# A change to a kernel

A Trainium2 kernel in raw Bass. Each change is traced through the code before it is run; then its result is given, and at the end why.

## The inputs

From the reference program:

~~~python
kernel_name = 'mk_sandwich_d1_jaxref_r4_72d827'
_drawn_inputs = setup_inputs
def setup_inputs(seed: int=0):
    np.random.seed(seed)
    _w = jnp.asarray
    def _L0_attn_setup():
        import jax, jax.numpy as jnp
        import numpy as np
        D_MODEL = 256
        NUM_HEADS = 16
        D_H = D_MODEL // NUM_HEADS
        BATCH, SEQ = (4, 512)
        key = jax.random.key(seed)
        kx, kq, kk, kv, ko = jax.random.split(key, 5)
        sigma = (2.0 / (D_MODEL + D_MODEL)) ** 0.5
        def trunc(k):
            return jax.random.truncated_normal(k, -3.0, 3.0, (D_MODEL, D_MODEL), dtype=jnp.float32) * sigma
        return {'x': jax.random.normal(kx, (BATCH, SEQ, D_MODEL), dtype=jnp.float32), 'Wq': trunc(kq), 'Wk': trunc(kk), 'Wv': trunc(kv), 'Wo': trunc(ko)}
    _L0_attn_in = _L0_attn_setup()
    def _L0_ffn_setup():
        import jax, jax.numpy as jnp
        import numpy as np
        ALPHA = 1.702
        LIMIT = 7.0
        TOP_K = 2
        key = jax.random.key(seed)
        ks = jax.random.split(key, 4)
        B, S, H, E, I = (2, 256, 256, 8, 512)
        return {'hidden_states': jax.random.normal(ks[0], (B, S, H), jnp.float32), 'router_weight': jax.random.normal(ks[1], (E, H), jnp.float32), 'router_bias': jnp.zeros((E,), jnp.float32), 'gate_up_proj': jax.random.normal(ks[2], (E, H, 2 * I), jnp.float32) * 0.02, 'gate_up_bias': jnp.zeros((E, 2 * I), jnp.float32), 'down_proj': jax.random.normal(ks[3], (E, I, H), jnp.float32) * 0.02, 'down_bias': jnp.zeros((E, H), jnp.float32)}
    _L0_ffn_in = _L0_ffn_setup()
    _d = {'L0_attn_x': _L0_attn_in['x'], 'L0_attn_Wq': _L0_attn_in['Wq'], 'L0_attn_Wk': _L0_attn_in['Wk'], 'L0_attn_Wv': _L0_attn_in['Wv'], 'L0_attn_Wo': _L0_attn_in['Wo'], 'L0_ffn_router_weight': _L0_ffn_in['router_weight'], 'L0_ffn_router_bias': _L0_ffn_in['router_bias'], 'L0_ffn_gate_up_proj': _L0_ffn_in['gate_up_proj'], 'L0_ffn_gate_up_bias': _L0_ffn_in['gate_up_bias'], 'L0_ffn_down_proj': _L0_ffn_in['down_proj'], 'L0_ffn_down_bias': _L0_ffn_in['down_bias']}
    _x0 = _d['L0_attn_x']
    _d['L0_attn_x'] = jax.random.normal(jax.random.fold_in(jax.random.key(seed), 1), (8, 1024, 256), dtype=_x0.dtype)
    del _x0
    return _d
def setup_inputs(seed=0):
    import zlib
    import numpy as np
    out = dict(_drawn_inputs(seed))
    spreads = {'L0_ffn_router_bias': (0.0, 0.486),
     'L0_ffn_gate_up_bias': (0.0, 0.1),
     'L0_ffn_down_bias': (0.0, 0.1)}
    factors = {}
    for name, (base, spread) in spreads.items():
        noise = np.random.default_rng([zlib.crc32(name.encode()), seed]).standard_normal(out[name].shape)
        drawn = base * np.exp(spread * noise) if base else spread * noise
        out[name] = jnp.asarray(drawn.astype(out[name].dtype))
    for name, factor in factors.items():
        out[name] = (out[name] * factor).astype(out[name].dtype)
    return out
~~~

## The kernel

This version passes the check below. Parts that the changes do not touch are left out, as marked.

~~~python
from contextlib import ExitStack
import concourse.bass as bass
from concourse import mybir
ALU = mybir.AluOpType
ACT = mybir.ActivationFunctionType
AX = mybir.AxisListType
F32 = mybir.dt.float32
BF16 = mybir.dt.bfloat16
I32 = mybir.dt.int32
U32 = mybir.dt.uint32
P = 128
QUAD = 32
B, S, D = 8, 1024, 256
T = B * S
H, DH = 16, 16
KT = D // P
HALF = 512
# ... lines 18 to 31 left out
TILES = T * TOPK // P + E
# ... lines 33 to 56 left out
def due(starts, offset, slot):
    return [n for n, start in enumerate(starts) if start + offset == slot]
def attention_layer(nc, x, wq_t, wk_t, wv_t, wo_t, router_t, router_bias, qk_parts, v_aug, o_t, rden, x1, xs, acc, consts, ident_b, after,
                    kept, expert_weights, w_dn_in, biases_in):
    HEADS, QUADS = B * H, B * H // 4
    SETS, AHEAD = 3, 6
    MAXC = [(i, k0, min(HALF, (i + 1) * P - k0)) for i in range(SB) for k0 in range(0, (i + 1) * P, HALF)]
    EXPC = [(j, q0 := max(j * P, bank * HALF), (bank + 1) * HALF - q0)
            for bank in range(2) for j in range(SB) if j * P < (bank + 1) * HALF]
    NM, NE = len(MAXC), len(EXPC)
    FIRST = sum(q0 < HALF for j, q0, w in EXPC)
    RS, RE, RP, RJ = 3, 3, 16, 4
    ROWS_AT, HIGH_AT = 7, 3
    LOWEST = -3.0e38
    DIAGONAL = [c for c, (j, q0, w) in enumerate(EXPC) if q0 == j * P]
    ND = len(DIAGONAL)
    PAIRS, PER = T // 256, 4
    WIDE = 2 * P
# ... lines 75 to 81 stand in the diff
    GROUPS = [range(PER * b, PER * b + PER) for b in range(B - 1)] + [range(LATE, LATE + 2), range(LATE + 2, PAIRS)]
# ... lines 83 to 97 stand in the diff
    with ExitStack() as ctx:
        def sb(name, shape, dt=F32):
            return ctx.enter_context(nc.sbuf_tensor(name, shape, dt))
        def sem(name):
            return ctx.enter_context(nc.semaphore(name))
        space, w_dn, b_dn, b_gu, gate_up_bias, down, down_bias = expert_weights
        w_qk = space[:, 0:1024].rearrange("p (k n) -> p k n", k=KT)
        w_v = space[:, 1024:1536].rearrange("p (k n) -> p k n", k=KT)
        ax = space[:, 1536:2560].rearrange("p (u c d) -> p u c d", u=2, c=2)
        xn = space[:, 2560:3072].rearrange("p (c d) -> p c d", c=2)
        xn_t = space[:, 3072:4096].rearrange("p (u k t) -> p u k t", u=2, k=KT)
# ... lines 109 to 129 left out
        w_o = sb("w_o", [P, KT, D])
        w_r = sb("w_r", [P, KT, E])
        bias_r = sb("bias_r", [P, E])
        o_in = sb("o_in", [P, 2, KT, WIDE])
        den = sb("den", [P, 2, H * WIDE // P])
        rd_in = sb("rd_in", [P, 2, KT, WIDE])
# ... lines 136 to 138 left out
        h = sb("c_h", [P, 2, 2 * PER, ROW])
        h_t = sb("h_t", [P, KT, WIDE])
# ... lines 141 to 146 left out
        logits = sb("logits", [P, 2, 2 * PER, E])
        top = sb("top", [P, 2, 2 * PER, E])
        top_at = sb("top_at", [P, 2, 2 * PER, E], U32)
        diff = sb("diff", [P, 2 * PER, E])
        ex = sb("ex", [P, 2 * PER, E])
        total = sb("total", [P, 2 * PER])
# ... lines 153 to 170 left out
        ps_s = ctx.enter_context(nc.psum_tensor("ps_s", [P, RS, HALF], F32))
        ps_e = ctx.enter_context(nc.psum_tensor("ps_e", [P, RE, HALF], F32))
        ps_o = ctx.enter_context(nc.psum_tensor("ps_o", [P, HALF], F32))
        ps_w = ctx.enter_context(nc.psum_tensor("ps_w", [P, HALF], F32))
# ... lines 175 to 185 left out
        a_xn, a_tps, a_xt, a_qk, a_p1, a_r1, a_p2, a_p3, a_v, a_vout = (sem("a_" + n) for n in (
# ... lines 187 to 192 left out
        c_den, c_on, c_w, c_raw, c_st, c_agg, c_varred, c_negated, c_rooted, c_shifted = (sem("c_" + n) for n in (
            "den", "on", "w", "raw", "st", "agg", "var", "neg", "root", "shift"))
        c_yn, c_x1, c_hn, c_tps, c_ht, c_r, c_lg, c_top, c_ix = (sem("c_" + n) for n in (
            "yn", "x1", "hn", "tps", "ht", "r", "lg", "top", "ix"))
# ... lines 197 to 205 left out
        o_v = o_t.rearrange("(b t q) (s z d) (j c) -> b j t z q s d c", b=B, t=KT, s=4, z=2, c=WIDE)[:, :, :, 0]
        den_v = o_t.rearrange("(b q) (s r) (j c n) -> b j r q s c n", b=B, s=4, j=PER, n=H * WIDE // P)[:, :, DH]
        def w_view(bank):
            return bank.rearrange("p (c d) -> p c d", c=2)
        def ring_of(g):
            b, first = GROUPS[g][0] // PER, GROUPS[g][0] % PER * 2
            return b % 2, first, len(GROUPS[g]) * 2
        def scatters_before(b):
            return sum(2 * PER * TOPK for e in range(b % 2, b, 2))
        block = ctx.enter_context(nc.Block())
        @block.sync
        def _(sp):
# ... lines 218 to 231 left out
            for j, w in enumerate((wq_t, wk_t)):
# ... lines 233 to 241 left out
            for g in SLOTS:
                quad, c = divmod(g, NE)
                for a in due(A_AT, 9, g):
                    u, b, j = a % 2, a // PER, a % PER
                    sp.wait_ge(a_p3, 2 * a + 2)
                    for m in range(4):
                        sp.dma_start(qk_parts[b, m // 2, m % 2, :, :, j * WIDE:(j + 1) * WIDE].rearrange("z p t -> p z t"),
                                     parts[:, u, :, m]).then_inc(qk_out[u], 16)
# ... lines 250 to 256 stand in the diff
                if g == BEGIN:
                    for u in range(2):
                        sp.wait_ge(qk_out[u], EARLY // 2 * Q_STORES * 16)
                        sp.wait_ge(v_out[u], EARLY // 2 * 16)
# ... lines 261 to 264 left out
                for r in due(C_AT, -6, g):
                    u, b, j = r % 2, r // PER, r % PER
                    sp.wait_ge(c_den, r + 1)
                    sp.dma_start(rden[r].rearrange("h (c t) -> (h c) t", c=P // H), den[:, u]).then_inc(rd_out[u], 16)
                for r in due(C_AT, -5, g):
# ... lines 270 to 273 left out
                    for t in range(KT):
                        sp.dma_start(rd_in[:, u, t], rden[r, t * 8:(t + 1) * 8].unsqueeze(1).broadcast_to([8, DH, WIDE])).then_inc(rd_loads[u], 16)
                    if r >= 2:
                        sp.wait_ge(c_x1, r - 1)
                    sp.dma_start(cx[:, u], x_v[r]).then_inc(cx_in[u], 16)
                if 0 < quad and quad + 2 < QUADS and c == 0:
                    for u in range(2):
                        sp.wait_ge(qk_out[u], ((quad + 2) // 4 + 1) * PER // 2 * Q_STORES * 16)
                    sp.wait_ge(e_done, quad * NE * 4)
                    load_heads(quad + 2)
                if 0 <= quad < QUADS and c == 6:
                    sp.wait_ge(o_copied, 2 * quad + 1)
                    sp.dma_start(o_t[quad, :, 0:HALF], ot[:, 0]).then_inc(o_out[0], 16)
                if 0 < quad <= QUADS and c == 2:
                    sp.wait_ge(o_copied, 2 * quad)
                    sp.dma_start(o_t[quad - 1, :, HALF:S], ot[:, 1]).then_inc(o_out[1], 16)
                    if quad + 2 < QUADS:
                        for u in range(2):
                            sp.wait_ge(v_out[u], ((quad + 2) // 4 + 1) * PER // 2 * 16)
# ... lines 293 to 296 left out
                for r in due(C_AT, -8, g):
                    u, b, j = r % 2, r // PER, r % PER
# ... lines 299 to 302 left out
                    if r >= 2:
                        sp.wait_ge(c_w, r - 1)
                    for t in range(KT):
                        sp.dma_start(o_in[:, u, t], o_v[b, j, t]).then_inc(o_loads[u], 16)
                for r in due(C_AT, 9, g):
                    sp.wait_ge(c_x1, r + 1)
                    sp.dma_start(x1_v[r], x1_sb[:, r % 2]).then_inc(x1_out[r % 2], 16)
                if g == NE * 27:
                    for u in range(2):
                        sp.wait_ge(qk_out[u], PAIRS // 2 * Q_STORES * 16)
                        sp.wait_ge(v_out[u], PAIRS // 2 * 16)
                    sp.wait_ge(a_v, PAIRS)
# ... lines 315 to 325 left out
            for u in range(2):
                sp.wait_ge(x1_out[u], PAIRS // 2 * 16)
                sp.wait_ge(o_out[u], QUADS * 16)
# ... lines 329 to 331 left out
        def _(pool):
# ... lines 333 to 342 left out
            for g in SLOTS:
                if 0 <= g < NE * QUADS and g % NE in DIAGONAL:
                    quad, c = divmod(g, NE)
# ... lines 346 to 350 left out
                head, part = divmod(g - BEGIN, HEAD_SLOTS)
# ... lines 352 to 355 left out
                if part == 2 and 1 <= head <= HEADS:
                    n = head - 1
                    slot = n % (SETS * 4)
                    pool.wait_ge(rows_sb, n + 1)
                    pool.dma_start(qs[ROWS:ROWS_M, slot], mrow[:]).then_inc(rows_in, 16)
                for a in pairs_due(-4, -14, g):
# ... lines 362 to 371 left out
                    pool.tensor_tensor(a_shift[:, u], a_minus[:, u], a_rstd[:, u], ALU.mult).then_inc(a_shifted, 1)
                for r in due(C_AT, -3, g):
                    u = r % 2
# ... lines 375 to 382 stand in the diff
                            pool.wait_ge(c_yn if k == 0 else c_hn, r - 1)
                        pool.tensor_tensor(c_var[:, k, u], c_mv[:, k, u, :, 1], consts["eps"][:, 0:2], ALU.add).then_inc(c_varred, 1)
                        pool.tensor_tensor(c_minus[:, k, u], c_mv[:, k, u, :, 0], consts["minus"][:, 0:2], ALU.mult).then_inc(c_negated, 1)
                        pool.wait_ge(c_varred, n + 1)
                        pool.tensor_tensor(c_rstd[:, k, u], c_var[:, k, u], consts["power"][:, 0:2], ALU.pow).then_inc(c_rooted, 1)
# ... lines 388 to 394 stand in the diff
                    if r >= 2:
# ... lines 396 to 404 stand in the diff
                    half, first, tiles = ring_of(n)
                    if k == 0:
                        pool.wait_ge(g_slots, n + 1)
                    pool.indirect_dma_start(out=xs, out_offset=bass.IndirectOffsetOnAxis(slot_i[:, half, first * TOPK + k:first * TOPK + k + 1], 0),
                                            in_=h[:, half, first + k // TOPK], in_offset=None).then_inc(scattered[half], 16)
        @block.vector
        def _(dve):
            dve.memset(vout, 1.0).then_inc(v_ones, 1)
            for sel in sels.values():
# ... lines 414 to 417 left out
            def maximum(m):
# ... lines 419 to 423 left out
                if k0 + w == (i + 1) * P:
                    if m >= RJ:
                        dve.wait_ge(s_cmax, m - RJ + 1)
                    dve.tensor_tensor_reduce(summed[:, m % RJ, 0:w], ps_s[:, m % RS, 0:w], after[:, HALF - w:HALF], 1.0, LOWEST,
                                             ALU.add, ALU.max, dst).then_inc(s_cmax, 1)
                else:
                    dve.reduce_max(dst, ps_s[:, m % RS, 0:w], AX.X).then_inc(s_cmax, 1)
# ... lines 431 to 438 left out
            def remainder(a, m):
                u, n = a % 2, 2 * a + m
                bank = ps_s[:, m] if a < EARLY else ps_w[:]
                dve.wait_ge(a_p1, n + 1)
                if n >= 2:
                    dve.wait_ge(a_p3, n - 1)
                dve.tensor_tensor(rest[:, m], bank.rearrange("p (w t) -> p w t", w=2), parts[:, u, 0, 2 * m:2 * m + 2],
                                  ALU.subtract).then_inc(a_r1, 1)
            def choose(n, q):
                half, first, tiles = ring_of(n)
                rows = slice(first, first + tiles)
                mine = h[:, half, rows]
                if q == 0:
                    dve.wait_ge(c_ix, GROUPS[n][-1] + 1)
                    if n >= 1:
                        dve.wait_ge(g_ex, n)
                    dve.tensor_tensor(diff[:, 0:tiles], top[:, half, rows], top[:, half, rows, 0:1].broadcast_to([P, tiles, E]),
                                      ALU.subtract).then_inc(g_ex_in, 1)
                    dve.tensor_copy(at_f[:, 0:tiles], top_at[:, half, rows, 0:TOPK]).then_inc(g_at, 1)
                elif q == 1:
                    dve.wait_ge(g_at, n + 1)
                    if n >= 1:
                        dve.wait_ge(g_prod, n)
                    for k in range(TOPK):
                        last = dve.tensor_tensor(hot[:, 0:tiles, k], iota_e.unsqueeze(1).broadcast_to([P, tiles, E]),
                                                 at_f[:, 0:tiles, k:k + 1].broadcast_to([P, tiles, E]), ALU.is_equal)
                    last.then_inc(g_hot, 1)
                elif q == 2:
                    dve.wait_ge(g_hot, n + 1)
                    dve.tensor_tensor(sels[tiles][:, 0:tiles], hot[:, 0:tiles, 0], hot[:, 0:tiles, 1], ALU.add).then_inc(g_sel, 1)
            def place(n, q):
                half, first, tiles = ring_of(n)
                rows = slice(first, first + tiles)
                mine = h[:, half, rows]
                b = GROUPS[n][0] // PER
                if q == 0:
# ... lines 475 to 477 left out
                    dve.tensor_tensor(pos[:, 0:tiles], ps_w[:, 0:tiles * E].rearrange("p (c e) -> p c e", e=E),
                                      base.unsqueeze(1).broadcast_to([P, tiles, E]), ALU.add).then_inc(g_pos, 1)
                    dve.wait_ge(g_pos, n + 1)
                    dve.tensor_tensor(base, base, ps_w[:, tiles * E:(tiles + 1) * E], ALU.add).then_inc(g_base, 1)
# ... lines 482 to 492 left out
                elif q == 3:
                    dve.tensor_copy(mine[:, :, D + 2:D + 4], at_f[:, 0:tiles])
                    dve.tensor_scalar(mine[:, :, D + 4], consts["place"][:, first:first + tiles], float(b * S), None, ALU.add)
# ... lines 496 to 499 left out
                    dve.tensor_copy(slot_i[:, half, first * TOPK:(first + tiles) * TOPK], slot_f[:, 0:tiles * TOPK]).then_inc(g_slots, 1)
            for g in SLOTS:
                for s in range(4):
                    m = (g - BEGIN) * 4 + s
# ... lines 504 to 506 left out
                        maximum(m)
                    if s == 0:
                        for r in due(C_AT, -6, g):
# ... lines 510 to 522 stand in the diff
                                dve.wait_ge(a_agg, a)
# ... lines 524 to 529 stand in the diff
                                dve.wait_ge(c_agg, MOMENTS.index((r - 1, 0)) + 1)
# ... lines 531 to 568 stand in the diff
                            dve.wait_ge(a_st, a + 1)
                            if a >= 2:
                                dve.wait_ge(a_shifted, a - 1)
# ... lines 572 to 579 stand in the diff
                                    dve.wait_ge(c_shifted, MOMENTS.index((r - 2, k)) + 1)
# ... lines 581 to 591 stand in the diff
            mark.on(dve.tensor_tensor(count[:], base, consts["region"], ALU.subtract))
            mark.wait(dve)
            mark.on(dve.tensor_tensor(above[:], count[:].unsqueeze(2).broadcast_to([P, E, T // P]),
# ... lines 595 to 604 left out
            dve.wait_ge(pv_done, QUADS * NE)
# ... lines 606 to 617 left out
        def _(act):
            act.preload_act_table(ACT.Exp)
            act.wait_ge(v_ones, 1)
            def exponential(g, s):
                quad, c = divmod(g, NE)
# ... lines 623 to 627 left out
                act.activation(pw[:, n % RP, 0:w], ps_e[:, n % RE, 0:w], ACT.Exp, scale=SCALE).then_inc(e_done, 1)
            def high(n):
# ... lines 630 to 632 left out
                act.activation(mpart[:, 0], rmax[:, n % 2], ACT.Copy).then_inc(s_mhi, 1)
            def head_out(quad, k):
                act.wait_ge(pv_done, quad * NE + (FIRST if k == 0 else NE))
                if quad >= 1:
                    act.wait_ge(o_out[k], quad * 16)
                act.activation(ot[:, k], ps_o[:], ACT.Copy).then_inc(o_copied, 1)
            def first_part(a, m):
                u, n = a % 2, 2 * a + m
                bank = ps_s[:, m] if a < EARLY else ps_w[:]
                act.wait_ge(a_qk, n + 1)
                if m == 0 and a >= 2:
                    act.wait_ge(qk_out[u], a // 2 * Q_STORES * 16)
                act.activation(parts[:, u, 0, 2 * m:2 * m + 2], bank.rearrange("p (w t) -> p w t", w=2), ACT.Copy).then_inc(a_p1, 1)
            def second_part(a, m):
                u, n = a % 2, 2 * a + m
                act.wait_ge(a_r1, n + 1)
                act.activation(parts[:, u, 1, 2 * m:2 * m + 2], rest[:, m], ACT.Copy).then_inc(a_p2, 1)
            for g in SLOTS:
                quad, c = divmod(g, NE)
                for s in range(4):
                    if 0 <= g + 1 < NE * QUADS:
                        exponential(g + 1, s)
                    head, m = divmod((g - BEGIN) * 4 + s, NM)
                    if m == HIGH_AT and 1 <= head <= HEADS:
                        high(head - 1)
                    if s == 1:
                        if 0 <= quad < QUADS and c == FIRST + 1:
                            head_out(quad, 0)
                        if 0 < quad <= QUADS and c == 1:
                            head_out(quad - 1, 1)
                    if s == 2:
                        for a in due(A_AT, 0, g):
                            act.wait_ge(a_tps, a + 1)
                            if a >= 2:
# ... lines 667 to 681 stand in the diff
                                act.wait_ge(v_out[u], a // 2 * 16)
                            bank = ps_s[:, 2] if a < EARLY else ps_w[:]
                            for t in range(2):
# ... lines 685 to 691 stand in the diff
                                act.wait_ge(a_tps, a)
                            for t in range(2):
# ... lines 694 to 713 stand in the diff
                                act.wait_ge(scattered[b % 2], scatters_before(b) * 16)
                            for t in range(2):
# ... lines 716 to 733 stand in the diff
            def bank_free():
                if used:
                    pe.wait_ge(*used[-1])
            def max_scores(m):
                head, c = divmod(m, NM)
                i, k0, w = MAXC[c]
                slot = head % (SETS * 4)
# ... lines 741 to 746 left out
                pe.matmul(ps_s[:, m % RS, 0:w], qs[0:ROWS, slot, i * P:(i + 1) * P], ks[0:ROWS, slot, k0:k0 + w],
# ... lines 748 to 752 left out
            def exp_scores(g, s):
                quad, c = divmod(g, NE)
                slot = quad % SETS * 4 + s
# ... lines 756 to 761 left out
                pe.matmul(ps_e[:, n % RE, 0:w], ks[0:ROWS_M, slot, j * P:(j + 1) * P], qs[0:ROWS_M, slot, q0:q0 + w],
                          start=True, stop=True).then_inc(e_scores, 1)
            def weigh(g):
                quad, c = divmod(g, NE)
                u = quad % SETS
                j, q0, w = EXPC[c]
                if c == 0:
                    pe.wait_ge(v_loads[u], (quad // SETS + 1) * 16)
                if c in (0, FIRST) and g > 0:
                    pe.wait_ge(o_copied, 2 * quad + (c == FIRST))
                if c in DIAGONAL:
                    pe.wait_ge(cut_done, quad * ND + DIAGONAL.index(c) + 1)
                else:
                    pe.wait_ge(e_done, g * 4 + 4)
                at = q0 % HALF
                for s in range(4):
                    last = pe.matmul(ps_o[s * QUAD:(s + 1) * QUAD, at:at + w], vs[:, u, j, s], pw[:, (g * 4 + s) % RP, 0:w],
                                     start=(j == 0), stop=(c + 1 in (FIRST, NE)))
                last.then_inc(pv_done, 1)
            def turn_over(a):
                bank = ps_e[:, 0] if a < EARLY else ps_w
                if a >= EARLY:
                    bank_free()
                    used.append((a_xt, a + 1))
                pe.wait_ge(a_xn, a + 1)
                for k in range(KT):
                    for t in range(2):
                        last = pe.transpose(bank[:, k * WIDE + t * P:k * WIDE + (t + 1) * P], xn[:, t, k * P:(k + 1) * P], consts["ident"])
                last.then_inc(a_tps, 1)
            def q_or_k(a, m, steps):
                u, n = a % 2, 2 * a + m
                bank = ps_s[:, m] if a < EARLY else ps_w
                if steps[0] == 0:
                    if m == 0:
                        pe.wait_ge(a_xt, a + 1)
                    if n == 0:
                        pe.wait_ge(qkv_w_in, 48)
                    if a >= EARLY:
                        bank_free()
                        used.append((a_r1, n + 1))
                    elif a >= 1:
                        pe.wait_ge(a_r1, n - 1)
                for step in steps:
                    w, k = divmod(step, KT)
                    last = pe.matmul(bank[:, w * WIDE:(w + 1) * WIDE], w_qk[:, k, (2 * m + w) * P:(2 * m + w + 1) * P], xn_t[:, u, k],
                                     start=(k == 0), stop=(k == KT - 1))
                if steps[-1] == 3:
                    last.then_inc(a_qk, 1)
            def values(a, t):
                bank = ps_s[:, 2] if a < EARLY else ps_w
                if t == 0:
                    if a >= EARLY:
                        bank_free()
                        used.append((a_vout, a + 1))
                    elif a >= 1:
                        pe.wait_ge(a_vout, a)
                for k in range(KT):
                    last = pe.matmul(bank[:, t * D:(t + 1) * D], xn_t[:, a % 2, k, t * P:(t + 1) * P], w_v[:, k],
                                     start=(k == 0), stop=(k == KT - 1))
                if t == 1:
                    last.then_inc(a_v, 1)
            def project(r, t):
                u = r % 2
                if t == 1:
                    bank = ps_w if r < LATE else ps_s[:, u]
                elif r < LATE:
                    bank = ps_w
                    bank_free()
                    used.append((c_raw, r + 1))
                else:
                    bank = ps_s[:, u]
                    if r == LATE:
                        pe.wait_ge(s_cmax, HEADS * NM)
                    elif r >= LATE + 2:
                        pe.wait_ge(c_raw, r - 1)
                if r == 0 and t == 0:
                    pe.wait_ge(c_weights_in, 48)
                if t == 0:
                    pe.wait_ge(c_on, r + 1)
                for k in range(KT):
                    last = pe.matmul(bank[:, t * D:(t + 1) * D], o_in[:, u, k, t * P:(t + 1) * P], w_o[:, k],
                                     start=(k == 0), stop=(k == KT - 1))
                if t == 1:
                    last.then_inc(c_w, 1)
            def turn_rows(r):
                if r < LATE:
                    bank = ps_w
                    bank_free()
                    used.append((c_ht, r + 1))
                else:
                    bank = ps_e[:, r % 2]
                    if r == LATE:
                        pe.wait_ge(e_done, NE * QUADS * 4)
                    elif r >= LATE + 2:
                        pe.wait_ge(c_ht, r - 1)
                pe.wait_ge(c_hn, r + 1)
                b, t0 = r // PER, r % PER * 2
                for k in range(KT):
                    for t in range(2):
                        last = pe.transpose(bank[:, k * WIDE + t * P:k * WIDE + (t + 1) * P],
                                            h[:, b % 2, t0 + t, k * P:(k + 1) * P], consts["ident"])
                last.then_inc(c_tps, 1)
            def route(r, t):
                if t == 0:
                    pe.wait_ge(c_ht, r + 1)
                    bank_free()
                    used.append((c_lg, r + 1))
                for k in range(KT):
                    last = pe.matmul(ps_w[:, t * E:(t + 1) * E], h_t[:, k, t * P:(t + 1) * P], w_r[:, k],
                                     start=(k == 0), stop=(k == KT - 1))
                if t == 1:
                    last.then_inc(c_r, 1)
            def rank(n):
                tiles = len(GROUPS[n]) * 2
                sel = sels[tiles]
                bank_free()
                used.append((g_base, n + 1))
                pe.wait_ge(g_sel, n + 1)
                pe.matmul(ps_w[:, 0:(tiles + 1) * E], consts["before_b"], sel[:, 0:tiles + 1].rearrange("p c e -> p (c e)"), start=True, stop=False)
                for f in range(tiles):
                    last = pe.matmul(ps_w[:, (f + 1) * E:(tiles + 1) * E].rearrange("p (c e) -> p c e", e=E), consts["ones_b"],
                                     sel[:, f:f + 1].broadcast_to([P, tiles - f, E]), start=False, stop=(f == tiles - 1))
                last.then_inc(g_k, 1)
            for g in SLOTS:
                if g == BEGIN:
                    pe.wait_ge(a_r1, 2 * EARLY)
                    pe.wait_ge(a_vout, EARLY)
                if g == -1:
                    pe.wait_ge(ones, 1)
                for s in range(4):
                    m = (g - BEGIN) * 4 + s
                    if 0 <= m < HEADS * NM:
                        max_scores(m)
                    if NM <= m < HEADS * NM + NM and m % NM == ROWS_AT:
                        max_rows(m // NM - 1)
# ... lines 897 to 934 stand in the diff
    with ExitStack() as ctx:
        def sb(name, shape, dt=F32):
            return ctx.enter_context(nc.sbuf_tensor(name, shape, dt))
        def sem(name):
            return ctx.enter_context(nc.semaphore(name))
        xin = sb("d_xin", [P, 2, ROW])
        w_gu = sb("w_gu", [P, 2, KT, 2 * I])
# ... lines 942 to 944 left out
        place = sb("place", [P, TILES + 3], I32)
        place_now = sb("place_now", [P, 2], I32)
        pad = sb("d_pad", [P, 1])
        x_t = sb("x_t", [P, 2, KT, P])
# ... lines 949 to 956 left out
        ps_x = ctx.enter_context(nc.psum_tensor("ps_x", [P, KT, P], F32))
# ... lines 958 to 992 left out
        def _(dve):
            def expert_of(n):
                return dve.value_load(table[0:1, 1, bass.ds(n, 1)], min_val=0, max_val=E - 1)
            def destine(n, i, u):
# ... lines 997 to 1000 left out
                dve.tensor_tensor(place[:, bass.ds(n, 1)], xin[:, u, D + 4:D + 5], consts["row"], ALU.max).then_inc(taken, 1)
# ... lines 1002 to 1036 left out
        def _(act):
            act.preload_act_table(ACT.Sigmoid)
            def rows(n, u):
                act.wait_ge(xt_ps, n + 1)
                act.activation(x_t[:, u], ps_x[:], ACT.Copy).then_inc(xt_ready, 1)
# ... lines 1042 to 1048 left out
            for pairs in (range(0, T // P), range(T // P, TILES // 2)):
                with act.Fori(pairs.start, pairs.stop) as i:
                    if pairs.start == 0:
                        load_x1(act, i)
                    for u in range(2):
# ... lines 1054 to 1059 left out
                        act.activation(y[:, u], biased[:, u], ACT.Copy, scale=weight[:, bass.ds(n, 1)]).then_inc(y_ready, 1)
        @block.gpsimd
        def _(pool):
            def prepare(n, u):
                pool.wait_ge(y_ready, n + 3)
                pool.tensor_tensor(place_now[:, u:u + 1], place[:, bass.ds(n, 1)], consts["zero"].bitcast(I32), ALU.add).then_inc(place_ready, 1)
# ... lines 1066 to 1088 left out
        def _(pe):
# ... lines 1090 to 1101 left out
            def turn_rows(u):
                for k in range(KT):
                    last = pe.transpose(ps_x[:, k], xin[:, u, k * P:(k + 1) * P], consts["ident"])
                last.then_inc(xt_ps, 1)
# ... lines 1106 to 1113 left out
            def turn(n, i, u, first=False):
# ... lines 1115 to 1130 left out
def combine_stage(nc, acc, x1, x1_in, out):
    STEPS = 2 * B
    RA, RO = 6, 3
    with ExitStack() as ctx:
        def sb(name, shape, dt=F32):
            return ctx.enter_context(nc.sbuf_tensor(name, shape, dt))
        def sem(name):
            return ctx.enter_context(nc.semaphore(name))
# ... lines 1139 to 1208 left out
def ffn_attention_kernel(nc, x, wq_t, wk_t, wv_t, wo_t, router_t, router_bias, gate_up, gate_up_bias, down, down_bias,
# ... lines 1210 to 1219 left out
    with ExitStack() as ctx:
        def sb(name, shape, dt=F32):
            return ctx.enter_context(nc.sbuf_tensor(name, shape, dt))
# ... lines 1223 to 1264 left out
    after = index[None, :] > index[:, None]
# ... lines 1266 to 1292 left out
~~~

## The check

Each version is built for the chip and then run in the instruction-level simulator with its race detector on. The run must end, and the outputs must be finite and agree with the reference within bounds. A version can fail by a data race, a semaphore race, a deadlock, NaN or inf, wrong values, a read of memory that it has not written, or a refusal by the build. The simulator fills memory that was never written with NaN and refuses most reads of bytes that still belong to an earlier tile. The race detector takes semaphore waits and drains, with what follows from them, as order. Queue order serves between TensorE's matmuls and transposes, except in the row-tile case below; on another engine it does not order a compute instruction's write after an earlier compute instruction's read, whatever the distance. It also counts as data races, when nothing orders them, two engines on one PSUM bank and 32-partition quadrant, reads included; two matmuls from different row tiles of one tiling mode into one bank and quadrant; and two Pool instructions in which different Q7 cores both read or both write the same 16 partitions, the cores being counted from each operand's start partition. A wait on an engine's compute instruction covers its earlier compute instructions. Most reads of SBUF or PSUM bytes last written under another tensor's name are refused, padding included.

## Change 1, to the kernel above

~~~diff
--- before.py
+++ after.py
@@ -75,7 +75,7 @@
     HEAD_SLOTS = NM // 4
     BEGIN = -AHEAD * HEAD_SLOTS
     EARLY = 4
-    A_AT = [BEGIN - 18 + 3 * a for a in range(EARLY)] + [BEGIN - 5, BEGIN + 2] + [NE * (a - 6) - 4 for a in range(6, PAIRS)]
+    A_AT = [BEGIN - 18 + 3 * a for a in range(EARLY)] + [BEGIN - 6, BEGIN + 1] + [NE * (a - 6) - 5 for a in range(6, PAIRS)]
     FIRST_EVEN = 6
     LATE = PAIRS - PER
     C_AT = [NE * (r + 4) + 3 for r in range(LATE)] + [NE * QUADS + d for d in (4, 7, 12, 15)]
@@ -83,15 +83,18 @@
     G_AT = [C_AT[pairs[-1]] for pairs in GROUPS]
     SCATTERS = [(n, k) for n, pairs in enumerate(GROUPS) for k in range(len(pairs) * 2 * TOPK)]
     STEADY = range(B - 1)
-    EVEN = [30 + d for turn in range(0, 4 * NE, NE) for d in (turn, turn + 6, turn + 7, turn + 9, turn + 10)]
+    EVEN = [34 + turn + d for turn in range(0, 3 * NE, NE) for d in (0, 3, 5, 5, 7, 9)]
     S_AT = [G_AT[n] + (EVEN[k] if n in STEADY else 22 + k) for n, k in SCATTERS]
     SLOTS = range(A_AT[0] - 6, max(S_AT) + 2)
-    MOMENTS = [(r, k) for slot, k, r in sorted((C_AT[r] + 3 + 6 * k, k, r) for r in range(PAIRS) for k in range(2))]
+    MOMENTS = [(r, k) for slot, k, r in sorted((C_AT[r] + 3 + (7 if r < LATE else 6) * k, k, r) for r in range(PAIRS) for k in range(2))]
     def groups_due(steady, late, slot):
         return [n for n, start in enumerate(G_AT) if start + (steady if n in STEADY else late) == slot]
+    def rows_due(steady, late, slot):
+        return [r for r, start in enumerate(C_AT) if start + (steady if r < LATE else late) == slot]
     def pairs_due(early, steady, slot):
         return [n for n, start in enumerate(A_AT) if start + (early if n < FIRST_EVEN else steady) == slot]
     LOADS = 12
+    NEVER = SLOTS.stop + NE * QUADS
     Q_STORES = 4
     base, table, expert_f = kept
     iota_e = consts["iota_e"]
@@ -250,7 +253,7 @@
                     sp.wait_ge(a_vout, a + 1)
                     sp.dma_start(v_aug[b, :, :, 2 * j:2 * j + 2].rearrange("s p c h d -> p s (c h d)"),
                                  vout[:, u].rearrange("p s c h d -> p s (c h d)")).then_inc(v_out[u], 16)
-                for a in pairs_due(-1, -9, g):
+                for a in pairs_due(-1, -8, g):
                     if a + 2 < PAIRS:
                         sp.wait_ge(a_xn, a + 1)
                         sp.dma_start(ax[:, a % 2], x_v[a + 2]).then_inc(ax_in[a % 2], 16)
@@ -375,8 +378,8 @@
                     pool.wait_ge(o_loads[u], (r // 2 + 1) * KT * 16)
                     pool.wait_ge(rd_loads[u], (r // 2 + 1) * KT * 16)
                     pool.tensor_tensor(o_in[:, u], o_in[:, u], rd_in[:, u], ALU.mult).then_inc(c_on, 1)
-                for k, offset in enumerate((5, 10)):
-                    for r in due(C_AT, offset, g):
+                for k, offsets in enumerate(((4, 4), (11, 10))):
+                    for r in rows_due(*offsets, g):
                         u, n = r % 2, MOMENTS.index((r, k))
                         pool.wait_ge(c_agg, n + 1)
                         if r >= 2:
@@ -388,7 +391,7 @@
                         pool.wait_ge(c_negated, n + 1)
                         pool.wait_ge(c_rooted, n + 1)
                         pool.tensor_tensor(c_shift[:, k, u], c_minus[:, k, u], c_rstd[:, k, u], ALU.mult).then_inc(c_shifted, 1)
-                for r in due(C_AT, 7, g):
+                for r in due(C_AT, 6, g):
                     u = r % 2
                     pool.wait_ge(c_yn, r + 1)
                     pool.wait_ge(cx_in[u], (r // 2 + 1) * 16)
@@ -396,9 +399,9 @@
                         pool.wait_ge(x1_out[u], r // 2 * 16)
                         pool.wait_ge(c_hn, r - 1)
                     pool.tensor_tensor(x1_sb[:, u], y[:, u], cx[:, u], ALU.add).then_inc(c_x1, 1)
-                for a in due(A_AT, 6, g):
+                for a in pairs_due(7, 8, g):
                     third(a, 1)
-                for a in due(A_AT, 3, g):
+                for a in due(A_AT, 4, g):
                     third(a, 0)
                 for i in due(S_AT, 0, g):
                     n, k = SCATTERS[i]
@@ -510,13 +513,9 @@
                             u = r % 2
                             dve.wait_ge(den_in[u], (r // 2 + 1) * 16)
                             dve.reciprocal(den[:, u], den[:, u]).then_inc(c_den, 1)
-                        for n in groups_due(19, 19, g):
-                            choose(n, 0)
+                        for n in groups_due(31, 20, g):
+                            choose(n, 2)
                     if s == 1:
-                        for n in groups_due(22, 19, g):
-                            choose(n, 1)
-                        for n in groups_due(27, 21, g):
-                            place(n, 0)
                         for a in pairs_due(-6, -16, g):
                             dve.wait_ge(ax_in[a % 2], (a // 2 + 1) * 16)
                             if a >= 1:
@@ -524,6 +523,8 @@
                             for t in range(2):
                                 last = dve.bn_stats(a_stats[:, t], ax[:, a % 2, t])
                             last.then_inc(a_st, 1)
+                        for a in due(A_AT, 3, g):
+                            remainder(a, 0)
                         for r in due(C_AT, 3, g):
                             dve.wait_ge(c_raw, r + 1)
                             if r >= 1:
@@ -531,38 +532,29 @@
                             for t in range(2):
                                 last = dve.bn_stats(c_stats[:, 0, t], y[:, r % 2, t])
                             last.then_inc(c_st, 1)
-                        for r in due(C_AT, 9, g):
+                        for r in rows_due(10, 9, g):
                             dve.wait_ge(c_x1, r + 1)
                             if r >= 1:
                                 dve.wait_ge(c_agg, MOMENTS.index((r - 1, 1)) + 1)
                             for t in range(2):
                                 last = dve.bn_stats(c_stats[:, 1, t], x1_sb[:, r % 2, t])
                             last.then_inc(c_st, 1)
-                        for r in due(C_AT, 17, g):
-                            half, t = r // PER % 2, r % PER * 2
-                            dve.wait_ge(c_lg, r + 1)
-                            for c in range(t, t + 2):
-                                last = dve.max(top[:, half, c], logits[:, half, c])
-                            last.then_inc(c_top, 1)
-                        for r in due(C_AT, 18, g):
+                        for r in rows_due(30, 18, g):
                             half, t = r // PER % 2, r % PER * 2
                             dve.wait_ge(c_top, r + 1)
                             for c in range(t, t + 2):
                                 last = dve.max_index(top_at[:, half, c], top[:, half, c], logits[:, half, c])
                             last.then_inc(c_ix, 1)
                     if s == 2:
-                        for n in groups_due(25, 19, g):
-                            choose(n, 2)
-                        for n in groups_due(27, 21, g):
+                        for n in groups_due(30, 19, g):
+                            choose(n, 0)
+                        for n in groups_due(32, 21, g):
                             place(n, 1)
-                        for n in groups_due(28, 21, g):
+                        for n in groups_due(33, 21, g):
                             place(n, 2)
-                        for n in groups_due(29, 21, g):
                             place(n, 3)
                     if s == 3:
-                        for a in due(A_AT, 2, g):
-                            remainder(a, 0)
-                        for a in due(A_AT, 4, g):
+                        for a in due(A_AT, 5, g):
                             remainder(a, 1)
                         for a in pairs_due(-5, -15, g):
                             u = a % 2
@@ -572,8 +564,8 @@
                             for t in range(2):
                                 last = dve.bn_aggr(a_mv[:, u, t], a_stats[:, t])
                             last.then_inc(a_agg, 1)
-                        for k, offset in enumerate((4, 9)):
-                            for r in due(C_AT, offset, g):
+                        for k, offsets in enumerate(((3, 3), (10, 9))):
+                            for r in rows_due(*offsets, g):
                                 u, n = r % 2, MOMENTS.index((r, k))
                                 dve.wait_ge(c_st, n + 1)
                                 if r >= 2:
@@ -581,11 +573,21 @@
                                 for t in range(2):
                                     last = dve.bn_aggr(c_mv[:, k, u, t], c_stats[:, k, t])
                                 last.then_inc(c_agg, 1)
-                        for r in due(C_AT, 16, g):
+                        for r in rows_due(26, 16, g):
                             half, t = r // PER % 2, r % PER * 2
                             dve.wait_ge(c_r, r + 1)
                             dve.tensor_tensor(logits[:, half, t:t + 2], ps_w[:, 0:2 * E].rearrange("p (c e) -> p c e", e=E),
                                               bias_r[:].unsqueeze(1).broadcast_to([P, 2, E]), ALU.add).then_inc(c_lg, 1)
+                        for r in rows_due(27, 17, g):
+                            half, t = r // PER % 2, r % PER * 2
+                            dve.wait_ge(c_lg, r + 1)
+                            for c in range(t, t + 2):
+                                last = dve.max(top[:, half, c], logits[:, half, c])
+                            last.then_inc(c_top, 1)
+                        for n in groups_due(30, 19, g):
+                            choose(n, 1)
+                        for n in groups_due(31, 20, g):
+                            place(n, 0)
             dve.wait_ge(g_base, len(GROUPS))
             dve.tensor_copy(zero_at[:], base).then_inc(zero_at_ready, 1)
             mark = Marks(chain, 0)
@@ -667,15 +669,13 @@
                                 act.wait_ge(a_v, a - 1)
                             bank = ps_e[:, 0] if a < EARLY else ps_w[:]
                             act.activation(xn_t[:, a % 2], bank.rearrange("p (k t) -> p k t", k=KT), ACT.Copy).then_inc(a_xt, 1)
-                        for a in due(A_AT, 2, g):
-                            first_part(a, 0)
+                        for a in due(A_AT, 6, g):
+                            second_part(a, 1)
                         for a in due(A_AT, 3, g):
                             second_part(a, 0)
-                        for a in due(A_AT, 4, g):
+                        for a in due(A_AT, 5, g):
                             first_part(a, 1)
-                        for a in due(A_AT, 5, g):
-                            second_part(a, 1)
-                        for a in due(A_AT, 6, g):
+                        for a in due(A_AT, 7, g):
                             u = a % 2
                             act.wait_ge(a_v, a + 1)
                             if a >= 2:
@@ -685,7 +685,7 @@
                                 last = act.activation(vout[:, u, :, t, :, 0:DH],
                                                       bank[:, t * D:(t + 1) * D].rearrange("p (s h d) -> p s h d", s=4, h=4), ACT.Copy)
                             last.then_inc(a_vout, 1)
-                        for a in pairs_due(-2, -10, g):
+                        for a in pairs_due(-2, -9, g):
                             u = a % 2
                             act.wait_ge(a_shifted, a + 1)
                             if a >= 1:
@@ -694,20 +694,14 @@
                                 last = act.activation(xn[:, t], ax[:, u, t], ACT.Identity, bias=a_shift[:, u, t:t + 1],
                                                       scale=a_rstd[:, u, t:t + 1])
                             last.then_inc(a_xn, 1)
-                        for r in due(C_AT, 1, g):
-                            bank = ps_w[:] if r < LATE else ps_s[:, r % 2]
-                            act.wait_ge(c_w, r + 1)
-                            if r >= 2:
-                                act.wait_ge(c_x1, r - 1)
-                            act.activation(y[:, r % 2], w_view(bank), ACT.Copy).then_inc(c_raw, 1)
-                        for r in due(C_AT, 6, g):
+                        for r in due(C_AT, 5, g):
                             u = r % 2
                             act.wait_ge(c_shifted, MOMENTS.index((r, 0)) + 1)
                             for t in range(2):
                                 last = act.activation(y[:, u, t], y[:, u, t], ACT.Identity, bias=c_shift[:, 0, u, t:t + 1],
                                                       scale=c_rstd[:, 0, u, t:t + 1])
                             last.then_inc(c_yn, 1)
-                        for r in due(C_AT, 11, g):
+                        for r in rows_due(15, 11, g):
                             u, b = r % 2, r // PER
                             act.wait_ge(c_shifted, MOMENTS.index((r, 1)) + 1)
                             if r % PER == 0 and b >= 2:
@@ -716,18 +710,27 @@
                                 last = act.activation(h[:, b % 2, r % PER * 2 + t, 0:D], x1_sb[:, u, t], ACT.Identity,
                                                       bias=c_shift[:, 1, u, t:t + 1], scale=c_rstd[:, 1, u, t:t + 1])
                             last.then_inc(c_hn, 1)
-                        for r in due(C_AT, 14, g):
+                        for r in rows_due(25, 14, g):
                             bank = ps_w[:] if r < LATE else ps_e[:, r % 2]
                             act.wait_ge(c_tps, r + 1)
                             if r >= 1:
                                 act.wait_ge(c_r, r)
                             act.activation(h_t[:], bank.rearrange("p (k t) -> p k t", k=KT), ACT.Copy).then_inc(c_ht, 1)
-                        for n in groups_due(20, 20, g):
+                        for n in groups_due(31, 20, g):
                             tiles = len(GROUPS[n]) * 2
                             act.wait_ge(g_ex_in, n + 1)
                             if n >= 1:
                                 act.wait_ge(g_row, n)
                             act.activation(ex[:, 0:tiles], diff[:, 0:tiles], ACT.Exp).then_inc(g_ex, 1)
+                    if s == 3:
+                        for a in due(A_AT, 2, g):
+                            first_part(a, 0)
+                        for r in rows_due(0, 1, g):
+                            bank = ps_w[:] if r < LATE else ps_s[:, r % 2]
+                            act.wait_ge(c_w, r + 1)
+                            if r >= 2:
+                                act.wait_ge(c_x1, r - 1)
+                            act.activation(y[:, r % 2], w_view(bank), ACT.Copy).then_inc(c_raw, 1)
         @block.tensor
         def _(pe):
             used = []
@@ -897,38 +900,41 @@
                     if 0 <= g + 1 < NE * QUADS:
                         exp_scores(g + 1, s)
                     if s == 0:
-                        for n in groups_due(27, 20, g):
+                        for a in due(A_AT, 5, g):
+                            q_or_k(a, 1, (3,))
+                        for n in groups_due(NEVER, 20, g):
                             rank(n)
-                        for a in due(A_AT, 4, g):
-                            q_or_k(a, 1, (1,))
                     if s == 1:
                         for a in due(A_AT, 0, g):
                             turn_over(a)
-                        for a in due(A_AT, 1, g):
+                        for a in due(A_AT, 2, g):
                             q_or_k(a, 0, (0, 1))
+                        for a in due(A_AT, 4, g):
+                            q_or_k(a, 1, (0, 1))
+                        for a in due(A_AT, 6, g):
+                            values(a, 0)
+                        for r in due(C_AT, 0, g):
+                            project(r, 0)
+                        for r in rows_due(25, 14, g):
+                            turn_rows(r)
+                        for r in rows_due(26, 16, g):
+                            route(r, 0)
+                            route(r, 1)
+                    if s == 2:
                         for a in due(A_AT, 2, g):
                             q_or_k(a, 0, (2, 3))
                         for a in due(A_AT, 4, g):
-                            q_or_k(a, 1, (2, 3))
-                        for a in due(A_AT, 5, g):
-                            values(a, 0)
+                            q_or_k(a, 1, (2,))
                         for a in due(A_AT, 6, g):
                             values(a, 1)
                         for r in due(C_AT, 0, g):
-                            project(r, 0)
-                        for r in due(C_AT, 1, g):
                             project(r, 1)
-                        for r in due(C_AT, 14, g):
-                            turn_rows(r)
-                        for r in due(C_AT, 16, g):
-                            route(r, 1)
-                    if s == 2:
-                        for a in due(A_AT, 3, g):
-                            q_or_k(a, 1, (0,))
-                        for r in due(C_AT, 15, g):
-                            route(r, 0)
-                if 0 < g <= NE * QUADS:
-                    weigh(g - 1)
+                        for n in groups_due(31, NEVER, g):
+                            rank(n)
+                if g % 2 == 0:
+                    for chunk in (g - 2, g - 1):
+                        if 0 <= chunk < NE * QUADS:
+                            weigh(chunk)
 def expert_stage(nc, xs, acc, gate_up, w_dn, biases, loaded, consts, table, expert_f, load_x1):
     b_gu, b_dn = biases
     weights_in, biases_in = loaded
~~~

### Trace

1. The hunks, in order.
 - Constants: `A_AT` entries from a=4 on move one slot earlier. `EVEN`, the `MOMENTS` spacing, `rows_due` and `NEVER` change.
 - SP: the `ax` reload moves from -9 to -8.
 - Pool: the c-moments move to (4,4) and (11,10), `c_x1` to +6, `third` to +4 and to 7 (early) or 8.
 - DVE: `choose`, `place`, `remainder`, the c statistics, `logits`, `top` and `top_at` get new slots.
 - ACT: `first_part(a, 0)` goes to +2 in s==3, `first_part(a, 1)` to +5, `second_part(a, 1)` to +6, the `vout` copy (`a_vout`) from +6 to +7, xn to -9, and `c_raw`, `c_yn`, `c_hn` and `c_ht` are moved.
 - PE: the users of `ps_w` are rescheduled, `rank` splits into steady and late, and `weigh` runs for two chunks on even slots.

2. Numbers. MAXC has 4 + 8 = 12 chunks, so NM=12 and HEAD_SLOTS=3. BEGIN = -18. EXPC has 4 + 8 chunks, so NE=12 and FIRST=4. QUADS=32, PAIRS=32, LATE=28. New `A_AT`: -36, -33, -30, -27, -24, -17, -5, 7, 19, ..., 295. `C_AT`: 51, ..., 375, then 388, 391, 396, 399. SLOTS starts at -42. The last scatter of group 6 is at 375+63 = 438, so the stop is 440.

3. Does pairing `weigh` starve the `pw` ring? RP=16 holds four chunks. In even slot g, ACT fills chunk g+1, which reuses chunk g-3, and `weigh(g-3)` was issued in slot g-2. In odd slot g+1 it fills chunk g+2, reusing g-2, issued at the end of slot g. `head_out(quad, 0)` at c=5 needs chunk c=3, issued at c=4. The next bank half, c=4, is issued at c=6, after that copy. Chunks 382 and 383 are issued at g=384. This closes.

4. Do scatters or moments fall out of order? `EVEN[15]` = 34+24+5 = 63, and the reuse of `h` two batches later is at C[4b]+15, against a last scatter at C[4b]+3. Group 6 has `place(n, 3)` at 408 and its first scatter at 409. `MOMENTS` uses C+10 for steady k=1 and C+9 for late, matching `rows_due(10, 9, g)`. Around the change: 378, 385, 391, 394, 397, 400. Pool follows one slot later in the same order. This closes.

5. `rank` with NEVER = 824: G_AT[0]=87, so 87+824 is never a slot. Steady `rank` is at G+31, s==2, after `choose(n, 2)` at G+31, s==0. Late `rank` is at G+20, s==0, and waits only for DVE work that does not need it. The order closes.

6. Early pairs, a=0..3, spaced by 3. `first_part(0, 1)` is at -31 s==2 and `first_part(1, 0)` at -31 s==3, so `a_p1` counts in order. `second_part(0, 1)` and `second_part(1, 0)` both fall in slot -30, with (a,1) listed first. `third(0, 1)` and `third(1, 0)` both fall in -29, again with (a,1) first. `remainder(1, 1)` at -28 needs `a_p3` of 2, which `third(0, 1)` supplies at -29. At BEGIN, PE waits `a_r1` 8 (`remainder(3, 1)` at -22) and `a_vout` 4 (slot -20). Both arrive.

7. Pair 4 starts at -24 and uses `ps_w`, because EARLY=4. PE: `turn_over(4)` at -24, `q_or_k(4, 0)` at -22, `q_or_k(4, 1)` at -20 and -19, and `values(4, 0)` and `values(4, 1)` at -18. `values` runs `used.append((a_vout, a + 1))`, so the last entry of `used` is (a_vout, 5).

8. Pair 5 starts at -17. On PE, slot -17, s==1 calls `turn_over(5)`. As 5 >= EARLY, it runs `bank_free()`, that is `pe.wait_ge(*used[-1])`, a wait for `a_vout >= 5`. No other `ps_w` user is traced between `values(4, 1)` and this call, since `C_AT` starts at 51.

9. Who supplies the fifth `a_vout`? Only the ACT copy with `last.then_inc(a_vout, 1)`, once per pair, now under `for a in due(A_AT, 7, g)`. For a=4 that is slot -24+7 = -17, s==2.

10. What does ACT do before it in slot -17, s==2? The first loop of that s==2 body is `for a in due(A_AT, 0, g): act.wait_ge(a_tps, a + 1)`. For g=-17 it selects a=5, so ACT waits for `a_tps >= 6`. The `vout` loop comes later in the same body. Could another engine give the sixth `a_tps`? Its increment is on the last transpose of `turn_over`, once per pair, so the sixth belongs to `turn_over(5)`. That stands behind the wait of step 8.

11. The cycle: PE holds `turn_over(5)` for `a_vout >= 5`. ACT's a=4 `vout` copy stands behind its wait for `a_tps >= 6`. That count comes only from PE's `turn_over(5)`. Each engine carries out its waits in program order, and the Trainium skill gives ACT a strict FIFO queue, so the later copy cannot pass the wait. PE's reordering is only the pull-ahead of weight loads and supplies no transpose completion past a wait.

12. Check against the old offsets: pair 4 at -23, pair 5 at -16, `vout` at +6 = -17, one slot before `turn_over(5)`. The spacing of 7 is unchanged, while the copy moved from +6 to +7. In the steady part the spacing is 12 (pair 6 follows pair 5 by 12 too), so only the step from pair 4 to pair 5 meets this. Early pairs escape, because `turn_over` does not call `bank_free` for a < 4, and at a = 4 `used` is still empty.

13. Remaining places, briefly. xn for a=5 is at -19 and needs `a_tps` 5 from `turn_over(4)` at -24, so it does not block. `ax` for a=6 is requested at -25 and used at -21. In the steady part, `ps_w` users follow phases 7, 9, 10, 11-0, 1, 3, 4, 5 without interleaving. `rank` at phase 10 s==2 waits for `remainder(a, 0)` at phase 10 s==1, which arrives.

14. Weighing: the traced schedules close except at slot -17. There the circular wait is independent of timing and comes near the start, ahead of any output. No race was found in the printed part before it. The forecast is a deadlock between PE and ACT over `a_vout` and `a_tps`.

Verdict before the run: it deadlocks (chance of passing: 3 in 100).

### Result

The version deadlocked.

~~~text
DeadlockException: Deadlock detected!
simulate(): machine quiescent with 7 timeline(s) still parked — deadlock:
  Core 0: ACT waits for PE, PE waits for ACT.
  The program has branches, so an instruction said to be still to come may never run.
  Core 0: ACT is stuck at I-10766 (EventSemaphore, just before kernel.py:671): a_tps (Sem140) is 5 and must be >= 6. PE I-15865 (Matmult, kernel.py:792) would add 1, but comes 4 instructions after I-15861, where PE is stuck; 26 more instructions would add to it.
  Core 0: PE is stuck at I-15861 (EventSemaphore, just before kernel.py:792): a_vout (Sem148) is 4 and must be >= 5. ACT I-10771 (Activation, kernel.py:685) would add 1, but comes 4 instructions after I-10766, where ACT is stuck; 27 more instructions would add to it.
  Core 0: DVE is stuck at I-4481 (TensorReduce, kernel.py:433): s_scores (Sem113) is 6 and must be >= 7. PE I-15867 (Matmult, kernel.py:750) would add 1, but comes 5 instructions after I-15861, where PE is stuck; 1529 more instructions would add to it.
  Core 0: PL is stuck at I-1800 (TensorTensor, kernel.py:358): s_mhi (Sem116) is 0 and must be >= 1. ACT I-10773 (Activation, kernel.py:635) would add 1, but comes 5 instructions after I-10766, where ACT is stuck; 127 more instructions would add to it.
  Core 0: SP is stuck at I-175 (DMACopy, kernel.py:254): a_vout (Sem148) is 4 and must be >= 5. ACT I-10771 (Activation, kernel.py:685) would add 1, but comes 4 instructions after I-10766, where ACT is stuck; 27 more instructions would add to it.
~~~

## Trying a fix

Steps 8 to 11 found it: PE at I-15861 is `turn_over(5)` wanting `a_vout` 5 (it is 4), and ACT at I-10766 wants `a_tps` 6 (it is 5) ahead of pair 4's copy. The copy must precede that wait. Tracing its loop first keeps every slot.

~~~diff
--- before.py
+++ after.py
@@ -664,4 +664,14 @@
                             head_out(quad - 1, 1)
                     if s == 2:
+                        for a in due(A_AT, 7, g):
+                            u = a % 2
+                            act.wait_ge(a_v, a + 1)
+                            if a >= 2:
+                                act.wait_ge(v_out[u], a // 2 * 16)
+                            bank = ps_s[:, 2] if a < EARLY else ps_w[:]
+                            for t in range(2):
+                                last = act.activation(vout[:, u, :, t, :, 0:DH],
+                                                      bank[:, t * D:(t + 1) * D].rearrange("p (s h d) -> p s h d", s=4, h=4), ACT.Copy)
+                            last.then_inc(a_vout, 1)
                         for a in due(A_AT, 0, g):
                             act.wait_ge(a_tps, a + 1)
@@ -676,14 +686,4 @@
                         for a in due(A_AT, 5, g):
                             first_part(a, 1)
-                        for a in due(A_AT, 7, g):
-                            u = a % 2
-                            act.wait_ge(a_v, a + 1)
-                            if a >= 2:
-                                act.wait_ge(v_out[u], a // 2 * 16)
-                            bank = ps_s[:, 2] if a < EARLY else ps_w[:]
-                            for t in range(2):
-                                last = act.activation(vout[:, u, :, t, :, 0:DH],
-                                                      bank[:, t * D:(t + 1) * D].rearrange("p (s h d) -> p s h d", s=4, h=4), ACT.Copy)
-                            last.then_inc(a_vout, 1)
                         for a in pairs_due(-2, -9, g):
                             u = a % 2
~~~

In slot -17 ACT now copies pair 4's values, which `values(4, 1)` finished issuing in slot -18, before it waits for `turn_over(5)`. That frees PE. Offsets 7 and 0 meet in no other slot, and the counts and space stay the same. The remaining risk is a later fault that the early deadlock hid, in the moved router work or the paired `weigh`; the printed schedule appears to close there, but some waits are left out. Chance of passing: 80 in 100.

The patched version passed the check.

The run confirms that the cycle between PE and ACT is gone and that no later fault was behind it for the check; it was not run on a chip. The patch cures the fault. Every slot and count of the change stays, and no wait is added. The copy's order against ACT's other printed work changes in slot -17 alone, so nothing of the change is given up, and no other printed place needs mending.

## Why change 1 failed

The deciding rule comes from the code and the message: an engine carries out its waits in program order, so a cycle of such waits never ends, whatever the timing. Before the change the copy stood a whole slot ahead of the next pair's turn, so the order of the loops inside a slot did not matter.

A chip would be harmed too: the hang guide in the Trainium skill names an unsatisfiable set of semaphore waits as a cause of hangs. Not run there.

The trace in hindsight. The forecast of a deadlock was right. Steps 8 to 11 decided it, and step 12 correctly traces it to the copy's move from +6 to +7 across a spacing of 7.

Step 4 is false in one list: "391, 394, 397, 400" leaves out pair 30, whose first moment is at 396+3 = 399, between 397 and 400. The conclusion about order stands, since `MOMENTS` sorts by the same offsets. Its two `h` offsets also do not hold for the last batch, b=7, whose rows are late: there the reuse is at C[28]+11 = 399 and the last scatter of group 5 at 327+63 = 390, which is C[28]+2. The reuse is still the later.

The patched version keeps the two-chunk `weigh`, the `rank` split and the new scatter and moment slots, so the doubts closed in steps 3 to 6 and 13 are settled for the check.

To carry over. When a copy that frees a shared PSUM bank moves to a later slot, compare its new offset with the smallest spacing between iterations that share that bank (here 7, from pair 4 to pair 5). Where that producer waits for the copy, the copy must stand before its own engine's wait on the producer. With that wait at offset 0, as here, a smaller offset of the copy keeps this order, an equal one leaves it to the order of the loops within the slot, and a larger one breaks it.
